# A change to a kernel

A Trainium2 kernel in raw Bass. Each change is traced through the code before it is run; then its result is given, and at the end why.

## The inputs

From the reference program:

~~~python
kernel_name = 'mk_decoder_preln_d1_seqx_r4_5ef8a4'
~~~

The reference program's inputs, by name, type and shape:

~~~text
x: float32 [16, 256, 512]
ctx_2048: float32 [16, 256, 512]
L0_attn_wq: float32 [512, 512]
L0_attn_wk: float32 [32, 512]
L0_attn_wv: float32 [32, 512]
L0_attn_wo: float32 [512, 512]
L0_attn_k_compress_w: float32 [8, 32]
L0_attn_v_compress_w: float32 [8, 32]
L0_attn_k_decompress_w: float32 [32, 8]
L0_attn_v_decompress_w: float32 [32, 8]
L0_xattn_w: float32 [512]
L0_xattn_u: float32 [512]
L0_ffn_w_gate: float32 [2048, 512]
L0_ffn_w_up: float32 [2048, 512]
L0_ffn_w_down: float32 [512, 2048]
L0_ffn_ln_weight: float32 [2048]
~~~

## The kernel

This version passes the check below.

~~~python
import numpy as np
import concourse.bass as bass
from concourse import mybir
from concourse.alu_op_type import AluOpType as ALU
fp32 = mybir.dt.float32
bf16 = mybir.dt.bfloat16
ACT = mybir.ActivationFunctionType
AX = mybir.AxisListType
B, S, D = 16, 256, 512
H, HD, MLA = 16, 32, 8
I = 2048
P = 128
NT = S // P
NC = D // P
NI = I // P
BLK = 64
QW = 3 * BLK
QE = HD + 1
QP = 3 * QE
SUM = HD + 1
ROUNDS = 2 * NC
FN = 512
NF = I // FN
MAGIC = 12582912.0
LN_EPS, RMS_EPS, QUANT_EPS, SUM_EPS = 1e-5, 1e-6, 1e-5, 1e-8
U_BOUND = 80.0
class Steps:
    def __init__(self, nc, name, engine, known, unit=1, once=False):
        self.name, self.engine, self.unit = name, engine, unit
        self.sem = nc.alloc_semaphore("s_" + name)
        self.steps, self.per_run = known.get(name, ({}, 1))
        self.base = 0 if once else unit * self.per_run
        if self.base:
            engine.sem_inc(self.sem, self.base)
        self.found, self.n, self.i, self.waited, self.most = {}, 0, 0, {}, 0
    def begin(self, i):
        self.i, self.n, self.waited = i, 0, {}
    def resume(self, i):
        self.i, self.waited = i, {}
    def done(self, instruction, label):
        self.n += 1
        self.found[label] = self.n
        self.most = max(self.most, self.n)
        instruction.then_inc(self.sem, self.unit)
    def _wait(self, other, k, back):
        rel = k - back * other.per_run
        if self.waited.get(other.name, -10**9) >= rel:
            return
        self.waited[other.name] = rel
        value = (other.i * other.per_run + rel) * other.unit + other.base
        if not isinstance(value, int) or value > other.base:
            self.engine.wait_ge(other.sem, value)
    def after(self, other, label, back=0):
        self._wait(other, other.steps.get(label, 0), back)
    def own(self):
        self._wait(self, self.n, 0)
    def earlier(self, other):
        self._wait(other, 0, 0)
    def ended(self, other, runs):
        self.engine.wait_ge(other.sem, runs * other.per_run * other.unit + other.base)
    def carry(self, spare):
        self.engine.memset(spare, 0.0)
def build(nc, a, out, scratch, kv_scratch, known):
    def sb(name, shape, dt=fp32):
        return nc.alloc_sbuf_tensor(name, shape, dt)
    ident = sb("ident", [P, P])
    ident_bf = sb("ident_bf", [P, P], bf16)
    cos_q = sb("cos_q", [P, NT, HD])
    sin_q = sb("sin_q", [P, NT, HD])
    rope_kv = sb("rope_kv", [3 * HD, S])
    blend = sb("blend", [P, NT * H * 2])
    minus_half = sb("minus_half", [P, 2])
    ln_eps = sb("ln_eps", [P, 2])
    spare = sb("spare", [P, 1])
    warm = sb("warm", [P, 1])
    wq_sb = sb("wq_sb", [P, NC, D])
    wo_sb = sb("wo_sb", [P, NC, D])
    wkv_sb = sb("wkv_sb", [P, NC, 3 * HD])
    squeeze = sb("squeeze", [3 * HD, 2 * MLA])
    grow_k = sb("grow_k", [2 * MLA, P])
    grow_v = sb("grow_v", [2 * MLA, HD])
    w_up_gate = sb("w_up_gate", [P, 2, NC, I], bf16)
    w_down = sb("w_down", [P, NI, D], bf16)
    lnw = sb("lnw", [P, I])
    wu = sb("wu", [P, 2, NC])
    wkv_s = sb("wkv_s", [P, 8, NC])
    decay_tab = sb("decay_tab", [P, NC, S])
    bonus_tab = sb("bonus_tab", [P, NC, S])
    abs_sums = sb("abs_sums", [P, 3, NC])
    abs_sum = sb("abs_sum", [P, 3])
    abs_tot = sb("abs_tot", [P, 3])
    w_mean = sb("w_mean", [P, 3])
    w_scale = sb("w_scale", [P, 3])
    ext = sb("ext", [P, 4, B])
    ext1 = sb("ext1", [P, 4])
    ext_all = sb("ext_all", [P, 4])
    grid = sb("grid", [P, 3, 2])
    wide = sb("wide", [P, 3, NC * S])
    xT, heads_T = [wide[:, k, :].rearrange("p (c s) -> p c s", c=NC) for k in (0, 1)]
    q_stack = wide[:, 1:3, :].rearrange("p k n -> p (k n)").bitcast(bf16).rearrange("p (h s) -> p h s", h=H)
    k_stack = sb("k_stack", [P, S], bf16)
    k_row = sb("k_row", [P, 2])
    k_shift = sb("k_shift", [P, 1])
    k_scale = sb("k_scale", [P, 1])
    ctx_b = sb("ctx_b", [P, NT, D])
    kv_b = sb("kv_b", [P, S + NT * HD])
    v_q = kv_b[:, S:].rearrange("p (t e) -> p t e", t=NT)
    v_win = sb("v_win", [P, NT, 3, SUM])
    prob = sb("prob", [P, 2, NT, 2, QW])
    rec = sb("rec", [P, NT * H * 2])
    tok = sb("tok", [P, NT, D])
    att_all = sb("att_all", [P, NT * H * 2 * SUM])
    att = att_all[:, :].rearrange("p (n e) -> p n e", e=SUM)
    q_rope, q_sin = [att_all[:, k * NT * H * QE:(k + 1) * NT * H * QE].rearrange("p (t h e) -> p t h e", t=NT, e=QE)
                     for k in (0, 1)]
    q_parts = [flat[:, 0:H * QP // 2].bitcast(bf16).rearrange("p (h n e) -> p h n e", h=H, n=3)
               for flat in (tok[:, :, :].rearrange("p t d -> p (t d)"),
                            prob[:, :, :, :, :].rearrange("p a b c q -> p (a b c q)"))]
    x1 = sb("x1", [P, NT, D])
    sums = sb("sums", [P, 4 * NC * S + 2 * NC * (S + 1)])
    E, Ev, G, Gv = [sums[:, k * NC * S:(k + 1) * NC * S].rearrange("p (c s) -> p c s", c=NC) for k in range(4)]
    num_state, den_state = [
        sums[:, 4 * NC * S + k * NC * (S + 1):4 * NC * S + (k + 1) * NC * (S + 1)]
        .rearrange("p (c s) -> p c s", c=NC) for k in (0, 1)]
    tok_f = sb("tok_f", [P, NT, D])
    amax = sb("amax", [P, 2, NT])
    q_tok = sb("q_tok", [P, NT, D], bf16)
    x2_new = sb("x2_new", [P, NT, D])
    x2 = sb("x2", [P, NT, D])
    qT = sb("qT", [P, NC, S], bf16)
    deq = sb("deq", [P, 2, NT])
    gated = sb("gated", [P, 2, FN])
    hid = sb("hid", [P, 2, FN])
    hid_w = sb("hid_w", [P, NT, I])
    hid_q = sb("hid_q", [P, NT, I], bf16)
    hid_T = sb("hid_T", [P, NT, NI, P], bf16)
    fs = sb("fs", [P, NT, NF + 8])
    def placed(where, at, n):
        return where[:, at:at + n]
    steps_t = x2_new[:, 0, :].rearrange("p (n s) -> p n s", n=2)
    x_in = [placed(sums, u * NT * D, NT * D).rearrange("p (t d) -> p t d", t=NT) for u in (0, 1)]
    xn_in = [placed(sums, (2 + u) * NT * D, NT * D).rearrange("p (t d) -> p t d", t=NT) for u in (0, 1)]
    xT_in = [placed(sums, (4 + u) * NC * S, NC * S).rearrange("p (c s) -> p c s", c=NC) for u in (0, 1)]
    roped_kv = [placed(att_all, u * S, S)[0:3 * HD, :] for u in (0, 1)]
    small_kv = [placed(att_all, (2 + u) * S, S)[0:2 * MLA, :] for u in (0, 1)]
    kv_raw = [placed(att_all, 4 * S + u * (S + NT * HD), S + NT * HD) for u in (0, 1)]
    stage = [hid_w[:, 0, :], hid_w[:, 1, :], hid_T[:, :, :, :].rearrange("p t c s -> p (t c s)").bitcast(fp32)]
    ln_stats = {n: (sb(f"stats_{n}", [P, NT, 6]), sb(f"mv_{n}", [P, NT, 2]), sb(f"rstd_{n}", [P, NT]))
                for n in ("u0", "u1", "att", "wkv")}
    bank = [nc.alloc_psum_tensor(f"bank{k}", [P, 512], fp32) for k in range(8)]
    bank_bf = [bank[k][:, :].bitcast(bf16) for k in range(8)]
    def in_bank(k, c):
        return bank[k][:, :].rearrange("p (c s) -> p c s", c=c)
    every = []
    def steps(name, engine, unit=1, once=False):
        every.append(Steps(nc, name, engine, known, unit, once))
        return every[-1]
    te, ve, se, ge, sy = nc.tensor, nc.vector, nc.scalar, nc.gpsimd, nc.sync
    pe_const = steps("const_pe", te)
    first_ld, ld = steps("first_loads", se, 16, True), steps("const_loads", ge, 16, True)
    wv, wa, wg = [steps("const_" + n, e, once=True) for n, e in (("dve", ve), ("act", se), ("pool", ge))]
    for dst, src in ((ident, "ident"), (rope_kv, "rope_kv"), (squeeze, "squeeze"), (grow_k, "grow_k"),
                     (grow_v, "grow_v")):
        first_ld.done(se.dma_start(dst.ap(), a[src]), src)
    first_ld.done(se.dma_start(wkv_sb[:, :, :], a["wkvT"].rearrange("(c p) n -> p c n", p=P)), "wkvT")
    for dst, src in ((ident_bf, "ident_bf"), (cos_q, "cos_q"), (sin_q, "sin_q"), (blend, "blend"),
                     (wu, "wu"), (k_row, "k_row")):
        ld.done(ge.dma_start(dst.ap(), a[src]), src)
    for dst, src in ((wq_sb, "wqT"), (wo_sb, "woT")):
        ld.done(ge.dma_start(dst[:, :, :], a[src].rearrange("(c p) n -> p c n", p=P)), src)
    ld.done(ge.dma_start(steps_t, a["steps_t"]), "steps_t")
    ld.done(ge.dma_start(lnw[:, :], a["lnw"].to_broadcast([P, I])), "lnw")
    wv.done(ve.memset(minus_half[:, :], -0.5), "half")
    wv.done(ve.memset(ln_eps[:, :], LN_EPS), "eps")
    wv.done(ve.memset(ext[:, :, :], -3.0e38), "no_ext")
    wg.after(wv, "eps")
    for e in (te, ve, se):
        e.wait_ge(first_ld.sem, first_ld.base + 16 * first_ld.per_run)
    kd = [steps(f"keys_load{u}", sy, 16) for u in (0, 1)]
    ks = [steps(f"keys_store{u}", se, 16) for u in (0, 1)]
    kr = [steps(f"keys_raw{u}", se, 16) for u in (0, 1)]
    kf, kfg = steps("keys_norm_dve", ve), steps("keys_norm_pool", ge)
    kp, kv, ka = steps("keys_pe", te), steps("keys_dve", ve), steps("keys_act", se)
    front, back_ = (*kd, kf, kfg), (*ks, *kr, kp, kv, ka)
    both = (0, 1)
    def keys_load(j):
        for s in front:
            s.begin(j)
        for u in both:
            kd[u].after(kf, f"norm{u}", back=1)
            kd[u].done(sy.dma_start(x_in[u], a["x"][j * 2 + u].rearrange("(t p) d -> p t d", p=P)), "x")
    def keys_norm():
        for u in both:
            st, mv, rs = ln_stats[f"u{u}"]
            kf.after(kd[u], "x")
            kf.after(kfg, f"rstd{u}", back=1)
            for t in range(NT):
                kf.done(ve.bn_stats(st[:, t, :], x_in[u][:, t, :]), "bn")
            kf.own()
            kf.carry(spare[:, :])
            for t in range(NT):
                kf.done(ve.bn_aggr(mv[:, t, :], st[:, t, :]), f"mv{u}")
            kfg.after(kf, f"mv{u}")
            kfg.after(kf, f"norm{u}", back=1)
            kfg.done(ge.tensor_tensor(rs[:, :], mv[:, :, 1], ln_eps[:, :], op=ALU.add), "var")
            kfg.own()
            kfg.done(ge.tensor_tensor(rs[:, :], rs[:, :], minus_half[:, :], op=ALU.pow), f"rstd{u}")
    def keys_apply():
        for u in both:
            st, mv, rs = ln_stats[f"u{u}"]
            kf.after(kfg, f"rstd{u}")
            kf.after(kp, f"xT{u}", back=0 if kp.n else 1)
            for t in range(NT):
                kf.done(ve.tensor_scalar(xn_in[u][:, t, :], x_in[u][:, t, :], mv[:, t, 0:1],
                                         rs[:, t:t + 1], ALU.subtract, ALU.mult), f"norm{u}")
    def keys_transpose(ahead):
        for u in both:
            kp.after(kf, f"norm{u}", back=ahead)
            kp.after(ka, f"xT{u}", back=1)
            for c in range(NC):
                for t in range(NT):
                    last = te.transpose(in_bank(4 * u + c // 2, 2)[:, c % 2, t * P:(t + 1) * P],
                                        xn_in[u][:, t, c * P:(c + 1) * P], ident[:, :])
                if c % 2:
                    kp.done(last, f"xT{u}" if c > 2 else f"half{u}")
        for u in both:
            ka.after(ks[u], "xT", back=1)
            ka.after(kp, f"kv{u}", back=1)
            for n, label in ((0, f"half{u}"), (1, f"xT{u}")):
                ka.after(kp, label)
                ka.done(se.copy(xT_in[u][:, 2 * n:2 * n + 2, :], in_bank(4 * u + n, 2)), label)
    def keys_project(j):
        for u in both:
            ks[u].after(ka, f"xT{u}")
            ks[u].done(se.dma_start(scratch[j * 2 + u], xT_in[u]), "xT")
            kp.after(ka, f"xT{u}")
            kp.after(kv, f"min{u}", back=1)
            for c in range(NC):
                last = te.matmul(bank[4 * u + 2][0:3 * HD, 0:S], wkv_sb[:, c, :], xT_in[u][:, c, :],
                                 start=c == 0, stop=c == NC - 1)
            kp.done(last, f"kv{u}")
        for u in both:
            kv.after(kp, f"kv{u}")
            kv.done(ve.tensor_tensor(roped_kv[u], bank[4 * u + 2][0:3 * HD, 0:S], rope_kv[:, :], op=ALU.mult),
                    f"roped{u}")
            kp.after(kv, f"roped{u}")
            kp.done(te.matmul(bank[4 * u + 3][0:2 * MLA, 0:S], squeeze[:, :], roped_kv[u], start=True, stop=True),
                    f"small{u}")
            ka.after(kp, f"small{u}")
            ka.done(se.copy(small_kv[u], bank[4 * u + 3][0:2 * MLA, 0:S]), f"small{u}")
    def keys_raw(j):
        for u in both:
            kp.after(ka, f"small{u}")
            kp.done(te.matmul(bank[4 * u + 2][:, 0:S], grow_k[:, :], small_kv[u], start=True, stop=True), f"k{u}")
            for t in range(NT):
                last = te.matmul(bank[4 * u + 3][:, t * HD:(t + 1) * HD], small_kv[u][:, t * P:(t + 1) * P],
                                 grow_v[:, :], start=t == 0, stop=True, skip_group_check=True)
            kp.done(last, f"v{u}")
        for u in both:
            b = j * 2 + u
            kv.after(kr[u], "raw", back=1)
            for n, (src, dst, rows) in enumerate(((bank[4 * u + 2][:, 0:S], kv_raw[u][:, 0:S], HD),
                                                  (bank[4 * u + 3][:, 0:NT * HD], kv_raw[u][:, S:], P))):
                kv.after(kp, "kv"[n] + f"{u}")
                kv.after(wv, "no_ext")
                kv.done(ve.tensor_copy(dst, src), f"raw{u}")
                kv.done(ve.tensor_reduce(ext[0:rows, 2 * n, bass.ds(b, 1)], src[0:rows], AX.X, ALU.max), "max")
                kv.done(ve.tensor_reduce(ext[0:rows, 2 * n + 1, bass.ds(b, 1)], src[0:rows], AX.X, ALU.min,
                                         negate=True), f"min{u}")
    def keys_store(j):
        for u in both:
            kr[u].after(kv, f"raw{u}")
            kr[u].done(se.dma_start(kv_scratch[j * 2 + u], kv_raw[u]), "raw")
    mats = [a["wgT"].rearrange("(c p) n -> c p n", p=P), a["wuT"].rearrange("(c p) n -> c p n", p=P),
            a["wdT"].rearrange("(k c p) n -> k p c n", p=P, c=NI // NC)]
    stage_as_loaded = [stage[0], stage[1], stage[2].rearrange("p (c n) -> p c n", n=D)]
    md, td = [[steps(f"{n}_loads{m}", sy, 16) for m in range(3)] for n in ("mean", "tern")]
    ma, ta, tv = steps("mean_act", se), steps("tern_act", se), steps("tern_dve", ve)
    def mean_load(m, k):
        md[m].after(ma, f"abs{m}", back=1)
        md[m].done(sy.dma_start(stage_as_loaded[m], mats[m][k]), "load")
    def mean_sum(m, k):
        ma.after(md[m], "load")
        ma.done(se.activation(stage[m], stage[m], ACT.Abs, accum_out=abs_sums[:, m, bass.ds(k, 1)]), f"abs{m}")
    def tern_load(m, k):
        td[m].after(tv, f"clip{m}", back=1)
        td[m].done(sy.dma_start(stage_as_loaded[m], mats[m][k]), "load")
    def tern_scale(m):
        ta.after(td[m], "load")
        ta.done(se.activation(stage[m], stage[m], ACT.Copy, scale=w_scale[:, m:m + 1]), f"scaled{m}")
    def tern_round(m, k):
        tv.after(ta, f"scaled{m}")
        tv.done(ve.tensor_scalar(stage[m], stage[m], MAGIC, MAGIC, ALU.add, ALU.subtract), f"round{m}")
        dst = w_up_gate[:, m, k, :] if m < 2 else \
            w_down[:, :, :].rearrange("p (k c) n -> p k (c n)", k=NC)[:, k, :]
        tv.own()
        tv.done(ve.tensor_scalar(dst, stage[m], 1.0, -1.0, ALU.min, ALU.max), f"clip{m}")
    def keys_run(j, k, second, ahead):
        for s in front:
            s.begin(j)
        for s in back_:
            s.begin(j)
        for s in (*td, ta, tv) if second else (*md, ma):
            s.begin(k)
        if ahead:
            keys_load(j + 1)
        for m in range(3):
            (tern_load if second else mean_load)(m, k)
        keys_transpose(int(ahead))
        keys_project(j)
        if ahead:
            keys_norm()
        if ahead:
            keys_apply()
        keys_raw(j)
        for m in range(3):
            if second:
                tern_scale(m)
                tern_round(m, k)
            else:
                mean_sum(m, k)
        keys_store(j)
    keys_load(0)
    keys_norm()
    keys_apply()
    with nc.Fori(0, NC) as j:
        keys_run(j, j, False, True)
    sc = {n: wkv_s[:, k, :] for k, n in enumerate(("grow", "neg_grow", "decay", "u", "h", "neg_h"))}
    for s in (wv, wa, pe_const):
        s.ended(ld, 1)
    w_, u_ = wu[:, 0, :], wu[:, 1, :]
    wv.done(ve.tensor_scalar(sc["grow"], w_, 0.0, None, ALU.max), "grow")
    wv.own()
    wv.done(ve.tensor_scalar(sc["neg_grow"], sc["grow"], -1.0, None, ALU.mult), "neg_grow")
    wv.done(ve.tensor_scalar(sc["decay"], w_, 0.0, None, ALU.min), "min")
    wv.done(ve.tensor_scalar(sc["u"], u_, U_BOUND, -U_BOUND, ALU.min, ALU.max), "u")
    wv.own()
    wv.done(ve.tensor_scalar(sc["h"], sc["u"], 0.5, None, ALU.mult), "h")
    wv.done(ve.tensor_scalar(sc["neg_h"], sc["u"], -0.5, None, ALU.mult), "neg_h")
    wv.done(ve.memset(v_win[:, :, :, :], 0.0), "v0")
    wv.own()
    wv.done(ve.memset(v_win[0:BLK, :, 0, HD:SUM], 1.0), "v1")
    wv.done(ve.memset(v_win[:, :, 1, HD:SUM], 1.0), "v2")
    wv.done(ve.memset(v_win[BLK:P, :, 2, HD:SUM], 1.0), "v3")
    wa.after(wv, "v3")
    wa.done(se.activation(sc["decay"], sc["decay"], ACT.Exp), "decay")
    for c in range(NC):
        wa.done(se.activation(decay_tab[:, c, :], steps_t[:, 0, :], ACT.Exp, scale=sc["neg_grow"][:, c:c + 1],
                              bias=sc["neg_h"][:, c:c + 1]), "decay_tab")
        wa.done(se.activation(bonus_tab[:, c, :], steps_t[:, 1, :], ACT.Exp, scale=sc["neg_grow"][:, c:c + 1],
                              bias=sc["h"][:, c:c + 1]), "bonus_tab")
    wv.ended(ma, NC)
    wv.done(ve.tensor_reduce(abs_sum[:, :], abs_sums[:, :, :], AX.X, ALU.add), "abs_sum")
    wg.after(wv, "abs_sum")
    wg.done(ge.partition_all_reduce(abs_tot[:, :], abs_sum[:, :], P, bass.bass_isa.ReduceOp.add), "abs_tot")
    wv.after(wg, "abs_tot")
    wv.done(ve.tensor_scalar(w_mean[:, :], abs_tot[:, :], 1.0 / (I * D), QUANT_EPS, ALU.mult, ALU.max), "mean")
    wv.own()
    wv.done(ve.reciprocal(w_scale[:, :], w_mean[:, :]), "w_scale")
    wa.after(wv, "w_scale")
    td[0].ended(ma, NC)
    last_run = B // 2 - 1
    with nc.Fori(NC, last_run) as j:
        keys_run(j, j - NC, True, True)
    keys_run(last_run, last_run - NC, True, False)
    gv, gg = steps("grid_dve", ve), steps("grid_pool", ge)
    gv.ended(kv, B // 2)
    gv.done(ve.tensor_reduce(ext1[:, :], ext[:, :, :], AX.X, ALU.max), "ext1")
    gg.after(gv, "ext1")
    gg.done(ge.partition_all_reduce(ext_all[:, :], ext1[:, :], P, bass.bass_isa.ReduceOp.max), "ext")
    gv.after(gg, "ext")
    both_ext = ext_all[:, :].rearrange("p (n m) -> p m n", m=2)
    gv.done(ve.tensor_tensor(grid[:, 0, :], both_ext[:, 0, :], both_ext[:, 1, :], op=ALU.add), "range")
    gv.own()
    gv.done(ve.tensor_scalar(grid[:, 0, :], grid[:, 0, :], 1.0 / 255.0, None, ALU.mult), "scale")
    gv.done(ve.tensor_scalar(grid[:, 2, :], both_ext[:, 1, :], -1.0, None, ALU.mult), "min")
    gv.own()
    gv.done(ve.reciprocal(grid[:, 1, :], grid[:, 0, :]), "inv")
    gv.done(ve.tensor_scalar(k_scale[:, :], grid[:, 0, 0:1], float(1.0 / np.sqrt(HD)), None, ALU.mult), "k_scale")
    gv.own()
    gv.done(ve.tensor_scalar(k_shift[:, :], grid[:, 2, 0:1], grid[:, 1, 0:1], 128.0, ALU.mult, ALU.add), "shift")
    gv.own()
    m_xT, m_x, m_ctx, m_kv = [steps(n, sy, 16) for n in ("load_xT", "load_x", "load_ctx", "load_kv")]
    pe, dve, act, pool = [steps("att_" + n, e) for n, e in (("pe", te), ("dve", ve), ("act", se), ("pool", ge))]
    wpe, wdve, wact, wpool = [steps("wkv_" + n, e) for n, e in (("pe", te), ("dve", ve), ("act", se), ("pool", ge))]
    fpe, fdve, fact, fpool = [steps("ffn_" + n, e) for n, e in (("pe", te), ("dve", ve), ("act", se), ("pool", ge))]
    f_out = [steps(f"store{t}", sy, 16) for t in range(NT)]
    att_steps = (m_xT, m_x, m_ctx, m_kv, pe, dve, act, pool)
    hand = steps("hand_x2", sy, 16)
    wkv_steps = (wpe, wdve, wact, wpool, hand)
    ffn_steps = (fpe, fdve, fact, fpool, *f_out)
    for s in (pe, act, pool, m_xT, dve):
        s.ended(kv, B // 2)
        s.ended(ka, B // 2)
        s.ended(kp, B // 2)
        for u in (0, 1):
            s.ended(ks[u], B // 2)
            s.ended(kr[u], B // 2)
    def table(on, function):
        on.own()
        on.done(se.activation(warm[:, :], ln_eps[:, 0:1], function), "table")
    def row_sums(on, key, src, t):
        on.done(ve.bn_stats(ln_stats[key][0][:, t, :], src[:, t, :]), "bn")
    def row_stats(on, pool_on, key):
        st, mv, rs = ln_stats[key]
        on.own()
        on.carry(spare[:, :])
        for t in range(NT):
            on.done(ve.bn_aggr(mv[:, t, :], st[:, t, :]), "mv")
        pool_on.after(on, "mv")
        pool_on.done(ge.tensor_tensor(rs[:, :], mv[:, :, 1], ln_eps[:, :], op=ALU.add), "var")
        pool_on.own()
        pool_on.done(ge.tensor_tensor(rs[:, :], rs[:, :], minus_half[:, :], op=ALU.pow), "rstd")
    def normalise(on, pool_on, key, src, dst, label):
        st, mv, rs = ln_stats[key]
        on.after(pool_on, "rstd")
        for t in range(NT):
            on.done(ve.tensor_scalar(dst[:, t, :], src[:, t, :], mv[:, t, 0:1], rs[:, t:t + 1],
                                     ALU.subtract, ALU.mult), label)
    def att_loads(b):
        m_xT.after(pe, "q1", back=1)
        m_xT.done(sy.dma_start(xT, scratch[b]), "xT")
        m_kv.after(pe, f"pv{ROUNDS - 1}", back=1)
        m_kv.done(sy.dma_start(kv_b[:, :], kv_scratch[b]), "kv")
        m_ctx.after(pe, "ctxT", back=1)
        m_ctx.done(sy.dma_start(ctx_b[:, :, :], a["ctx"][b].rearrange("(t p) d -> p t d", p=P)), "ctx")
    def att_load_x(b):
        m_x.after(wdve, "x2_1")
        m_x.done(sy.dma_start(x1[:, :, :], a["x"][b].rearrange("(t p) d -> p t d", p=P)), "x")
    def att_queries(t):
        pe.after(m_xT, "xT")
        pe.after(act, "exp1", back=1)
        for c in range(NC):
            last = te.matmul(bank[2 + t][:, :], xT[:, c, t * P:(t + 1) * P], wq_sb[:, c, :],
                             start=c == 0, stop=c == NC - 1)
        pe.done(last, f"q{t}")
    def att_grid():
        dve.after(m_kv, "kv")
        dve.after(pe, f"pv{ROUNDS - 1}", back=1)
        parts = ((0, kv_b[:, 0:S]), (1, kv_b[:, S:]))
        for n, x in parts:
            dve.done(ve.tensor_scalar(x, x, grid[:, 2, n:n + 1], grid[:, 1, n:n + 1],
                                      ALU.subtract, ALU.mult), "steps")
        dve.own()
        dve.done(ve.tensor_scalar(kv_b[:, :], kv_b[:, :], MAGIC, MAGIC, ALU.add, ALU.subtract), "round")
        dve.own()
        dve.done(ve.tensor_scalar(kv_b[:, :], kv_b[:, :], 0.0, 255.0, ALU.max, ALU.min), "clip")
        dve.own()
        dve.done(ve.tensor_scalar(k_stack[0:QP, :], kv_b[0:QP, 0:S], k_row[0:QP, 0:1], k_row[0:QP, 1:2],
                                  ALU.mult, ALU.add), "k")
        for part, lo, hi in ((0, 0, BLK), (1, 0, P), (2, BLK, P)):
            dve.done(ve.tensor_scalar(v_win[lo:hi, :, part, 0:HD], v_q[lo:hi, :, :], grid[lo:hi, 0, 1:2],
                                      grid[lo:hi, 2, 1:2], ALU.mult, ALU.add), "v")
    def att_rope(t):
        half = HD // 2
        dve.after(pe, f"q{t}")
        dve.after(pe, "kT", back=1)
        q = bank[2 + t][:, :].rearrange("p (h e) -> p h e", e=HD)
        rope, rest = q_rope[:, t, :, 0:HD], q_sin[:, t]
        dve.done(ve.tensor_tensor(rope, q, cos_q[:, t:t + 1, :].to_broadcast([P, H, HD]), op=ALU.mult), "cos")
        for lo, hi in ((0, half), (half, HD)):
            dve.done(ve.tensor_tensor(
                rest[:, :, lo:hi], q[:, :, half - lo:half - lo + half],
                sin_q[:, t:t + 1, lo:hi].to_broadcast([P, H, half]), op=ALU.mult), f"sin{t}")
        dve.own()
        dve.done(ve.tensor_tensor(rope, rope, rest[:, :, 0:HD], op=ALU.add), "rope")
    def att_parts(t):
        rope, rest = q_rope[:, t, :, 0:HD], q_sin[:, t]
        dve.own()
        total = q_rope[:, t, :, HD]
        dve.done(ve.tensor_reduce(total, rope, AX.X, ALU.add), "total")
        dve.own()
        dve.done(ve.tensor_scalar(total, total, k_shift[:, :], None, ALU.mult), "total")
        dve.own()
        parts = [q_parts[t][:, :, n, :] for n in range(3)]
        dve.done(ve.tensor_copy(parts[0], q_rope[:, t]), "high")
        dve.own()
        dve.done(ve.tensor_tensor(rest, q_rope[:, t], parts[0], op=ALU.subtract), "rest")
        dve.own()
        dve.done(ve.tensor_copy(parts[1], rest), "middle")
        dve.own()
        dve.done(ve.tensor_tensor(parts[2], rest, parts[1], op=ALU.subtract), f"parts{t}")
    def att_queries_T(t):
        pe.after(dve, "Ev", back=1)
        pe.after(dve, f"parts{t}")
        act.after(pe, "wo1", back=1)
        for k in (0, 1):
            for n in range(H // 2):
                last = te.transpose(bank_bf[2 * t + k][0:QP, n * P:(n + 1) * P],
                                    q_parts[t][:, k * H // 2 + n].rearrange("p n e -> p (n e)"), ident_bf[:, :])
            pe.done(last, f"partsT{t}{k}")
            act.after(pe, f"partsT{t}{k}")
            act.done(se.copy(q_stack[0:QP, k * H // 2:(k + 1) * H // 2, t * P:(t + 1) * P],
                             bank_bf[2 * t + k][0:QP, :].rearrange("p (h s) -> p h s", s=P)), f"stack{t}")
    def scores(r):
        gp, i = divmod(r, NC)
        head = 2 * gp * NC + i
        for kt in range(NT):
            if r >= 2:
                pe.after(act, f"prob{r - 2}{kt}")
            else:
                pe.after(act, "stack1")
                pe.after(dve, "v")
            q = q_stack[0:QP, head:head + NC + 1:NC, kt * BLK:kt * BLK + QW]
            s = bank[2 * (r % 2) + kt][:, 0:2 * QW].rearrange("p (g q) -> p g q", g=2)
            pe.done(te.matmul(s, k_stack[0:QP, kt * P:(kt + 1) * P], q, start=True, stop=True), f"s{r}{kt}")
            if r >= 2:
                act.after(pe, f"pv{r - 2}")
            else:
                act.after(pe, f"pv{ROUNDS - 2 + r}", back=1)
            act.after(pe, f"s{r}{kt}")
            act.done(se.activation(prob[:, r % 2, kt, :, :], s, ACT.Sigmoid, scale=k_scale[:, :]),
                     f"prob{r}{kt}")
    def window_sums(r):
        gp, i = divmod(r, NC)
        pe.after(act, f"att{r - 1}") if r else pe.after(wact, "qT", back=1)
        pe.after(act, f"prob{r}1")
        o = bank[7][:, 0:NT * 2 * 2 * SUM].rearrange("p (t g s) -> p t g s", t=NT, g=2)
        first = True
        for g in range(2):
            pa, pb = prob[:, r % 2, 0, g, :], prob[:, r % 2, 1, g, :]
            for lo, hi, t, p, q0, key_tile, parts, c0 in (
                    (0, P, 0, pa, 0, 0, (1, 3), 0),
                    (BLK, P, 0, pb, 0, 1, (0, 1), SUM),
                    (0, BLK, 1, pb, BLK, 1, (0, 2), 0),
                    (0, BLK, 1, pa, P, 0, (2, 3), 0),
                    (BLK, P, 1, pb, P, 1, (1, 3), 0)):
                last = te.matmul(
                    o[lo:hi, t, g, c0:c0 + SUM * (parts[1] - parts[0])], p[:, q0:q0 + hi - lo],
                    v_win[:, key_tile, parts[0]:parts[1], :].rearrange("p a e -> p (a e)"),
                    start=first, stop=True, skip_group_check=True)
                first = False
        pe.done(last, f"pv{r}")
        act.after(pe, f"pv{r}")
        hs = att[:, :, :].rearrange("p (t h s) e -> p t h (s e)", t=NT, h=H)
        for t in range(NT):
            act.done(se.copy(hs[:, t, 2 * gp * NC + i:(2 * gp + 1) * NC + i + 1:NC, :], o[:, t]), f"att{r}")
    def att_blend():
        dve.after(act, f"att{ROUNDS - 1}")
        row = att[:, :, HD]
        dve.done(ve.tensor_scalar(rec[:, :], row, SUM_EPS, None, ALU.add), "eps")
        dve.own()
        dve.done(ve.reciprocal(rec[:, :], rec[:, :]), "rec")
        dve.own()
        dve.done(ve.tensor_tensor(rec[:, :], rec[:, :], blend[:, :], op=ALU.mult), "weigh")
        dve.own()
        dve.done(ve.tensor_tensor(att[:, :, 0:HD], att[:, :, 0:HD],
                                  rec[:, :].unsqueeze(2).to_broadcast([P, NT * H * 2, HD]), op=ALU.mult), "win")
        dve.own()
        two = att[:, :, 0:HD].rearrange("p (n s) e -> p n s e", s=2)
        dve.after(pe, "kT", back=1)
        dve.done(ve.tensor_tensor(tok[:, :, :].rearrange("p t (h e) -> p (t h) e", e=HD), two[:, :, 0, :],
                                  two[:, :, 1, :], op=ALU.add), "att")
    def att_heads_T():
        pe.after(dve, "att")
        pe.after(fact, "hT11")
        for t in range(NT):
            for c in range(NC):
                last = te.transpose(in_bank(t, NC)[:, c, :], tok[:, t, c * P:(c + 1) * P], ident[:, :])
            pe.done(last, f"attT{t}")
            act.after(pe, f"attT{t}")
            act.done(se.copy(heads_T[:, :, t * P:(t + 1) * P], in_bank(t, NC)), f"attT{t}")
    def att_out():
        for t in range(NT):
            pe.after(act, f"attT{t}")
            for c in range(NC):
                last = te.matmul(bank[2 + t][:, :], heads_T[:, c, t * P:(t + 1) * P], wo_sb[:, c, :],
                                 start=c == 0, stop=c == NC - 1)
            pe.done(last, f"wo{t}")
        dve.after(m_x, "x")
        for t in range(NT):
            dve.after(pe, f"wo{t}")
            dve.done(ve.tensor_tensor(x1[:, t, :], bank[2 + t][:, :], x1[:, t, :], op=ALU.add), "x1")
            dve.own()
            row_sums(dve, "att", x1, t)
    def att_norm():
        row_stats(dve, pool, "att")
        dve.after(pe, "attT1")
        normalise(dve, pool, "att", x1, tok, "k_norm")
    def transposed(src, k0, label):
        for c in range(NC):
            for t in range(NT):
                last = te.transpose(in_bank(k0 + c // 2, 2)[:, c % 2, t * P:(t + 1) * P],
                                    src[:, t, c * P:(c + 1) * P], ident[:, :])
        pe.done(last, label)
    def att_context():
        pe.after(m_ctx, "ctx")
        transposed(ctx_b, 0, "ctxT")
    def att_exp():
        pe.after(dve, "k_norm")
        transposed(tok, 2, "kT")
        act.after(pe, "kT")
        act.after(wpool, "y")
        for k in (0, 1):
            act.done(se.activation(E[:, 2 * k:2 * k + 2, :], in_bank(2 + k, 2), ACT.Exp), f"exp{k}")
        dve.after(pe, "ctxT")
        dve.after(wpe, "yT1")
        for k in (0, 1):
            dve.after(act, f"exp{k}")
            dve.done(ve.tensor_tensor(Ev[:, 2 * k:2 * k + 2, :], in_bank(k, 2), E[:, 2 * k:2 * k + 2, :],
                                      op=ALU.mult), "Ev")
    def wkv_weights(k):
        label, dst, src, by = (("G", G, E, decay_tab), ("Gv", Gv, Ev, decay_tab), ("F", E, E, bonus_tab),
                               ("Fv", Ev, Ev, bonus_tab))[k]
        wpool.after(dve, "Ev", back=1)
        wpool.after(wdve, "state", back=1)
        if k == 2:
            wpool.own()
        wpool.done(ge.tensor_tensor(dst[:, :, :], src[:, :, :], by[:, :, :], op=ALU.mult), label)
    def wkv_scan():
        wdve.own()
        for state in (den_state, num_state):
            wdve.done(ve.memset(state[:, :, 0:1], 0.0), "zero")
        for state, src, label in ((den_state, G, "G"), (num_state, Gv, "Gv")):
            wdve.after(wpool, label)
            for c in range(NC):
                wdve.done(ve.tensor_tensor_scan(state[:, c, 1:S + 1],
                                                sc["decay"][:, c:c + 1].to_broadcast([P, S]), src[:, c, :],
                                                0.0, ALU.mult, ALU.add), "state")
    def wkv_add():
        wdve.own()
        wdve.after(wpool, "Fv")
        wdve.done(ve.tensor_tensor(E[:, :, :], E[:, :, :], den_state[:, :, 0:S], op=ALU.add), "den")
        wpool.after(wdve, "state")
        wpool.own()
        wpool.done(ge.tensor_tensor(Ev[:, :, :], Ev[:, :, :], num_state[:, :, 0:S], op=ALU.add), "num")
    def wkv_divide(c0):
        cs = slice(c0, c0 + NC // 2)
        wdve.own()
        wdve.done(ve.reciprocal(E[:, cs, :], E[:, cs, :]), f"inv{c0}")
        wpool.after(wdve, f"inv{c0}")
        wpool.own()
        wpool.done(ge.tensor_tensor(Ev[:, cs, :], Ev[:, cs, :], E[:, cs, :], op=ALU.mult), "y")
    def wkv_residual(t):
        k = 6 - t
        wpe.after(wpool, "y")
        wpe.after(*((fact, "hT01") if t else (fact, f"silu1{NF - 1}")))
        for c in range(NC):
            last = te.transpose(in_bank(k, NC)[:, c, :], Ev[:, c, t * P:(t + 1) * P], ident[:, :])
        wpe.done(last, f"yT{t}")
        wdve.after(wpe, f"yT{t}")
        wdve.after(dve, "x1", back=1)
        wdve.after(hand, "x2", back=1)
        wdve.done(ve.tensor_tensor(x2_new[:, t, :], bank[k][:, :], x1[:, t, :], op=ALU.add), f"x2_{t}")
    def wkv_norm():
        wdve.own()
        for t in range(NT):
            row_sums(wdve, "wkv", x2_new, t)
        row_stats(wdve, wpool, "wkv")
    def wkv_quantise():
        wdve.after(wpe, "qT", back=1)
        normalise(wdve, wpool, "wkv", x2_new, tok_f, "f_norm")
        wdve.own()
        am, inv = amax[:, 0, :], amax[:, 1, :]
        wdve.done(ve.tensor_reduce(am, tok_f[:, :, :], AX.X, ALU.max, apply_absolute_value=True), "amax")
        wdve.own()
        wdve.done(ve.tensor_scalar(am, am, QUANT_EPS, None, ALU.max), "clip")
        wdve.own()
        wdve.done(ve.reciprocal(inv, am), "inv")
        wdve.after(fdve, f"qscale{NT - 1}")
        wdve.after(fact, f"silu{NT - 1}{NF - 1}")
        for n in range(2):
            wdve.done(ve.tensor_scalar(deq[:, n, :], am, w_mean[:, n:n + 1], 1.0 / 127.0, ALU.mult, ALU.mult), "deq")
        wdve.own()
        wdve.done(ve.tensor_scalar(inv, inv, 127.0, None, ALU.mult), "scale")
        wdve.own()
        for t in range(NT):
            wdve.done(ve.tensor_scalar(tok_f[:, t, :], tok_f[:, t, :], inv[:, t:t + 1], None, ALU.mult), "scaled")
        wdve.own()
        for t in range(NT):
            wdve.done(ve.tensor_scalar(q_tok[:, t, :], tok_f[:, t, :], MAGIC, MAGIC, ALU.add, ALU.subtract), "q")
    def wkv_q_T(att_on):
        wpe.after(wdve, "q")
        if att_on:
            wpe.after(act, f"att{ROUNDS - 1}")
        both_t = bank_bf[7].rearrange("p (c s) -> p c s", c=NC)
        for t in range(NT):
            for c in range(NC):
                last = te.transpose(both_t[:, c, t * P:(t + 1) * P], q_tok[:, t, c * P:(c + 1) * P], ident_bf[:, :])
        wpe.done(last, "qT")
        wact.after(wpe, "qT")
        wact.after(fpe, f"u{NT - 1}{NF - 1}")
        wact.done(se.copy(qT[:, :, :], both_t), "qT")
    def wkv_hand_over():
        for t in range(NT):
            hand.after(f_out[t], "y")
        hand.after(wdve, "x2_1")
        hand.done(sy.dma_start(x2[:, :, :], x2_new[:, :, :]), "x2")
    def ffn_bank(k):
        if k >= 3:
            t, n = divmod((k - 3) // 2, NF)
            fpe.after(*((fdve, f"h{t}{n}") if (k - 3) % 2 else (fact, f"silu{t}{n}")))
        else:
            fpe.after(*((fdve, "out0"), (fact, "hT01"), (fdve, "out1"))[k], back=1)
        return 4 + k % 3
    def ffn_squares(t, n):
        fact.after(fdve, f"h{t}{n}")
        fact.done(se.activation(gated[:, n % 2, :], hid[:, n % 2, :], ACT.Square,
                                accum_out=fs[:, t, n:n + 1]), f"sq{t}{n}")
    def ffn_up(t, chunks, lag):
        def before(n):
            return (f"{t}{n - 2}", 0) if n >= 2 else (f"{1 - t}{n + 2}", 1 - t)
        for n in chunks:
            cols = slice(n * FN, (n + 1) * FN)
            used_by, back = before(n)
            fpe.after(wact, "qT", back=lag)
            used = []
            for m in (0, 1):
                used.append(ffn_bank(2 * (NF * t + n) + m))
                for c in range(NC):
                    last = te.matmul(bank[used[m]][:, :], qT[:, c, t * P:(t + 1) * P], w_up_gate[:, m, c, cols],
                                     start=c == 0, stop=c == NC - 1)
                fpe.done(last, f"{'gu'[m]}{t}{n}")
            gb, ub = used
            fact.after(fpe, f"g{t}{n}")
            fact.after(fact, f"sq{used_by}", back=back)
            fact.after(wdve, "deq", back=lag)
            fact.done(se.activation(gated[:, n % 2, :], bank[gb][:, :], ACT.Silu, scale=deq[:, 0, t:t + 1]),
                      f"silu{t}{n}")
            if n != chunks[0]:
                ffn_squares(t, n - 1)
            fdve.after(fpe, f"u{t}{n}")
            fdve.after(fact, f"silu{t}{n}")
            fdve.after(fact, f"sq{used_by}", back=back)
            fdve.after(fpool, f"z{used_by}", back=back)
            fdve.done(ve.tensor_tensor(hid[:, n % 2, :], bank[ub][:, :], gated[:, n % 2, :], op=ALU.mult),
                      f"h{t}{n}")
            fpool.after(fdve, f"h{t}{n}")
            fpool.after(fdve, f"q{t}", back=1)
            fpool.done(ge.tensor_tensor(hid_w[:, t, cols], hid[:, n % 2, :], lnw[:, cols], op=ALU.mult),
                       f"z{t}{n}")
    ffn_col = [{n: fs[:, t, NF + k:NF + k + 1] for k, n in enumerate(
        ("am", "ms", "rstd", "norm", "top", "inv", "qscale", "deq"))} for t in range(NT)]
    def ffn_peak(t):
        col, up = ffn_col[t], deq[:, 1, t:t + 1]
        fdve.after(fact, f"sq{t}{NF - 1}")
        fdve.done(ve.tensor_reduce(col["ms"], fs[:, t, 0:NF], AX.X, ALU.add), "ss")
        fdve.own()
        fdve.done(ve.tensor_scalar(col["ms"], col["ms"], up, up, ALU.mult, ALU.mult), "ms")
        fdve.own()
        fdve.done(ve.tensor_scalar(col["ms"], col["ms"], 1.0 / I, RMS_EPS, ALU.mult, ALU.add), f"ms{t}")
        fpool.after(fdve, f"ms{t}")
        fpool.done(ge.tensor_tensor(col["rstd"], col["ms"], minus_half[:, 0:1], op=ALU.pow), f"rstd{t}")
        fdve.after(fpool, f"z{t}{NF - 1}")
        fdve.done(ve.tensor_reduce(col["am"], hid_w[:, t, :], AX.X, ALU.max, apply_absolute_value=True), "am")
    def ffn_norm(t):
        col = ffn_col[t]
        fdve.own()
        fdve.after(fpool, f"rstd{t}")
        fdve.done(ve.tensor_scalar(col["norm"], col["rstd"], deq[:, 1, t:t + 1], None, ALU.mult), "norm")
        fdve.own()
        fdve.done(ve.tensor_scalar(col["top"], col["am"], col["norm"], QUANT_EPS, ALU.mult, ALU.max), "top")
        fdve.own()
        fdve.done(ve.reciprocal(col["inv"], col["top"]), "inv")
        fdve.done(ve.tensor_scalar(col["deq"], col["top"], w_mean[:, 2:3], 1.0 / 127.0, ALU.mult, ALU.mult), "deq")
        fdve.own()
        fdve.done(ve.tensor_scalar(col["inv"], col["inv"], 127.0, None, ALU.mult), "inv127")
        fdve.own()
        fdve.done(ve.tensor_scalar(col["qscale"], col["inv"], col["norm"], None, ALU.mult), f"qscale{t}")
    def ffn_quantise(t):
        fdve.own()
        fdve.done(ve.tensor_scalar(hid_w[:, t, :], hid_w[:, t, :], ffn_col[t]["qscale"], None, ALU.mult), "scaled")
        fdve.own()
        fdve.after(fpe, "hT11", back=1)
        fdve.done(ve.tensor_scalar(hid_q[:, t, :], hid_w[:, t, :], MAGIC, MAGIC, ALU.add, ALU.subtract), f"q{t}")
    def ffn_hidden_T(t, att_on):
        half = NI // 2
        if t == 0:
            fpe.after(fdve, f"h1{NF - 1}")
        elif att_on:
            fpe.after(act, f"prob{ROUNDS - 2}1")
        fpe.after(fdve, f"q{t}")
        for k in range(2):
            b = (4 if t == 0 else 0) + k
            for c in range(half):
                src = hid_q[:, t, (k * half + c) * P:(k * half + c + 1) * P]
                last = te.transpose(bank_bf[b][:, c * P:(c + 1) * P], src, ident_bf[:, :])
            fpe.done(last, f"hT{t}{k}")
            fact.after(fpe, f"hT{t}{k}")
            fact.after(fpe, f"down{t}", back=1)
            fact.done(se.copy(hid_T[:, t, k * half:(k + 1) * half, :],
                              bank_bf[b].rearrange("p (c s) -> p c s", c=half)), f"hT{t}{k}")
    def ffn_down(t, wkv_on):
        half = NI // 2
        if t and wkv_on:
            fpe.after(wdve, "x2_0")
        for c in range(NI):
            fpe.after(fact, f"hT{t}{c // half}")
            last = te.matmul(bank[(4, 6)[t]][:, :], hid_T[:, t, c, :], w_down[:, c, :],
                             start=c == 0, stop=c == NI - 1)
        fpe.done(last, f"down{t}")
    def ffn_out(b, t):
        fdve.after(fpe, f"down{t}")
        fdve.after(hand, "x2", back=1)
        fdve.done(ve.scalar_tensor_tensor(x2[:, t, :], bank[(4, 6)[t]][:, :], ffn_col[t]["deq"], x2[:, t, :],
                                          op0=ALU.mult, op1=ALU.add), f"out{t}")
        f_out[t].after(fdve, f"out{t}")
        f_out[t].done(sy.dma_start(out[b].rearrange("(t p) d -> t p d", p=P)[t], x2[:, t, :]), "y")
    def run(i, att_on=True, wkv_on=True, ffn_on=True, ahead_on=True):
        for s in att_steps:
            s.begin(i)
        for s in wkv_steps:
            s.begin(i - 1)
        for s in ffn_steps:
            s.resume(i - 2)
        def part(on, f, *args):
            if on:
                f(*args)
        def sums(r):
            part(att_on, window_sums, r)
            if r + 2 < ROUNDS:
                part(att_on, scores, r + 2)
        part(att_on, att_loads, i)
        part(att_on, att_grid)
        part(att_on, att_queries, 0)
        part(wkv_on, wkv_weights, 0)
        part(att_on, att_rope, 0)
        part(ffn_on, ffn_up, 0, (3,), 1)
        part(att_on, att_parts, 0)
        part(wkv_on, wkv_weights, 1)
        part(att_on, att_queries, 1)
        part(att_on, att_rope, 1)
        part(ffn_on, ffn_squares, 0, 3)
        part(ffn_on, ffn_up, 1, (0,), 1)
        part(wkv_on, wkv_weights, 2)
        part(att_on, att_parts, 1)
        part(ffn_on, ffn_squares, 1, 0)
        part(ffn_on, ffn_up, 1, (1,), 1)
        part(wkv_on, wkv_weights, 3)
        part(ffn_on, ffn_peak, 0)
        part(att_on, att_queries_T, 0)
        part(ffn_on, ffn_squares, 1, 1)
        part(ffn_on, ffn_up, 1, (2,), 1)
        part(att_on, att_queries_T, 1)
        part(ffn_on, ffn_norm, 0)
        part(ffn_on, ffn_up, 1, (3,), 1)
        if att_on:
            table(act, ACT.Sigmoid)
        part(att_on, scores, 0)
        part(att_on, scores, 1)
        part(ffn_on, ffn_squares, 1, 2)
        part(ffn_on, ffn_squares, 1, 3)
        part(ffn_on, ffn_quantise, 0)
        sums(0)
        part(wkv_on, wkv_scan)
        part(wkv_on, wkv_add)
        sums(1)
        part(ffn_on, ffn_hidden_T, 0, att_on)
        part(wkv_on, wkv_divide, 0)
        sums(2)
        part(wkv_on, wkv_divide, NC // 2)
        part(ffn_on, ffn_down, 0, wkv_on)
        sums(3)
        part(ffn_on, ffn_peak, 1)
        part(ffn_on, ffn_out, i - 2, 0)
        sums(4)
        part(wkv_on, wkv_residual, 0)
        part(ffn_on, ffn_norm, 1)
        sums(5)
        part(wkv_on, wkv_residual, 1)
        part(att_on, att_load_x, i)
        part(ffn_on, ffn_quantise, 1)
        part(wkv_on, wkv_norm)
        sums(6)
        sums(7)
        part(att_on, att_blend)
        part(ffn_on, ffn_hidden_T, 1, att_on)
        part(ffn_on, ffn_down, 1, wkv_on)
        part(att_on, att_heads_T)
        part(wkv_on, wkv_quantise)
        part(ffn_on, ffn_out, i - 2, 1)
        part(wkv_on, wkv_hand_over)
        part(att_on, att_out)
        part(wkv_on, wkv_q_T, att_on)
        if ahead_on:
            for s in ffn_steps:
                s.begin(i - 1)
            table(fact, ACT.Silu)
        part(att_on, att_context)
        part(att_on, att_norm)
        part(ahead_on, ffn_up, 0, (0, 1), 0)
        if att_on:
            table(act, ACT.Exp)
        part(att_on, att_exp)
        part(ahead_on, ffn_squares, 0, 1)
        part(ahead_on, ffn_up, 0, (2,), 0)
        part(ahead_on, ffn_squares, 0, 2)
    run(0, wkv_on=False, ffn_on=False, ahead_on=False)
    for s in (fpe, fdve, fact, fpool):
        s.ended(tv, NC)
    run(1, ffn_on=False)
    with nc.Fori(2, B) as i:
        run(i)
    run(B, att_on=False)
    run(B + 1, att_on=False, wkv_on=False, ahead_on=False)
    for t in range(NT):
        f_out[t].ended(f_out[t], B)
    return {s.name: (s.found, max(s.most, 1)) for s in every}
def tables():
    inv_freq = (1.0 / 10000.0 ** (np.arange(0, HD, 2, dtype=np.float32) / HD)).astype(np.float32)
    freqs = np.outer(np.arange(S, dtype=np.float32), inv_freq).astype(np.float32)
    emb = np.concatenate([freqs, freqs], -1)
    cos, sin = np.cos(emb), np.sin(emb)
    signed = np.concatenate([-sin[:, :HD // 2], sin[:, HD // 2:]], -1)
    alpha = np.linspace(0.0, 1.0, BLK, dtype=np.float32)
    block = np.concatenate([np.zeros(BLK, np.float32), alpha, alpha, alpha])
    blend = np.stack([1 - block, block], -1).reshape(NT, P, 1, 2).repeat(H, 2)
    t = np.arange(S, dtype=np.float32)
    return {
        "ident": np.eye(P, dtype=np.float32),
        "ident_bf": np.eye(P).astype(mybir.dt.np(bf16)),
        "cos_q": cos.reshape(NT, P, HD).transpose(1, 0, 2),
        "sin_q": signed.reshape(NT, P, HD).transpose(1, 0, 2),
        "rope_kv": np.concatenate([cos.T, signed.T, np.ones((HD, S), np.float32)]),
        "blend": blend.transpose(1, 0, 2, 3).reshape(P, NT * H * 2),
        "k_row": np.array([(0, 1) if p % QE == HD else (1, -128) for p in range(P)], np.float32),
        "steps_t": np.stack([t, np.maximum(t - 1, 0)])[None].repeat(P, 0),
    }
def kernel(**inputs):
    import concourse.bacc as bacc
    from concourse.bass_utils import run_bass_kernel_spmd
    g = {k: np.asarray(v) for k, v in inputs.items()}
    wk, kc, vc = g["L0_attn_wk"], g["L0_attn_k_compress_w"], g["L0_attn_v_compress_w"]
    kd, vd = g["L0_attn_k_decompress_w"], g["L0_attn_v_decompress_w"]
    half = HD // 2
    squeeze = np.zeros((3 * HD, 2 * MLA), np.float32)
    squeeze[0:HD, 0:MLA] = kc.T
    squeeze[HD:2 * HD, 0:MLA] = kc.T
    squeeze[2 * HD:, MLA:] = vc.T
    grow_k = np.zeros((2 * MLA, P), np.float32)
    grow_v = np.zeros((2 * MLA, HD), np.float32)
    for n in range(3):
        grow_k[0:MLA, n * QE:n * QE + HD] = kd.T
    grow_v[MLA:, :] = vd.T
    arrays = {
        **tables(),
        "x": g["x"], "ctx": g["ctx_2048"],
        "wqT": g["L0_attn_wq"].T, "woT": g["L0_attn_wo"].T,
        "wkvT": np.concatenate([wk, wk[half:], wk[:half], g["L0_attn_wv"]]).T,
        "squeeze": squeeze, "grow_k": grow_k, "grow_v": grow_v,
        "wu": np.stack([g["L0_xattn_w"].reshape(NC, P).T, g["L0_xattn_u"].reshape(NC, P).T], 1),
        "wgT": g["L0_ffn_w_gate"].T, "wuT": g["L0_ffn_w_up"].T, "wdT": g["L0_ffn_w_down"].T,
        "lnw": g["L0_ffn_ln_weight"].reshape(1, I),
    }
    arrays = {f"in_{k}": np.ascontiguousarray(v) for k, v in arrays.items()}
    known = {}
    for _ in range(2):
        nc = bacc.Bacc("TRN2", target_bir_lowering=False, num_devices=1)
        a = {k[3:]: nc.dram_tensor(k, v.shape, mybir.dt.from_np(v.dtype), kind="ExternalInput").ap()
             for k, v in arrays.items()}
        out = nc.dram_tensor("out", (B, S, D), fp32, kind="ExternalOutput").ap()
        scratch = nc.dram_tensor("x_norm_T", (B, P, NC, S), fp32).ap()
        kv_scratch = nc.dram_tensor("k_v_raw", (B, P, S + NT * HD), fp32).ap()
        known = build(nc, a, out, scratch, kv_scratch, known)
    r = run_bass_kernel_spmd(nc, [arrays], core_ids=[0])
    return r.results[0]["out"]
~~~

## The check

Each version is built for the chip and then run in the instruction-level simulator with its race detector on. The run must end, and the outputs must be finite and agree with the reference within bounds. A version can fail by a data race, a semaphore race, a deadlock, NaN or inf, wrong values, a read of memory that it has not written, or a refusal by the build. The simulator fills memory that was never written with NaN and refuses most reads of bytes that still belong to an earlier tile.

## Change 1, to the kernel above

~~~diff
--- before.py
+++ after.py
@@ -480,18 +480,22 @@
         dve.done(ve.tensor_copy(parts[1], rest), "middle")
         dve.own()
         dve.done(ve.tensor_tensor(parts[2], rest, parts[1], op=ALU.subtract), f"parts{t}")
-    def att_queries_T(t):
-        pe.after(dve, "Ev", back=1)
+    def att_stack(t, k):
+        act.after(pe, f"partsT{t}{k}")
+        act.after(pe, "wo1", back=1)
+        act.done(se.copy(q_stack[0:QP, k * H // 2:(k + 1) * H // 2, t * P:(t + 1) * P],
+                         bank_bf[2 * t + k][0:QP, :].rearrange("p (h s) -> p h s", s=P)), f"stack{t}{k}")
+    def att_queries_T(t, wkv_on):
+        if wkv_on:
+            pe.after(wdve, "Ev")
         pe.after(dve, f"parts{t}")
-        act.after(pe, "wo1", back=1)
         for k in (0, 1):
             for n in range(H // 2):
                 last = te.transpose(bank_bf[2 * t + k][0:QP, n * P:(n + 1) * P],
                                     q_parts[t][:, k * H // 2 + n].rearrange("p n e -> p (n e)"), ident_bf[:, :])
             pe.done(last, f"partsT{t}{k}")
-            act.after(pe, f"partsT{t}{k}")
-            act.done(se.copy(q_stack[0:QP, k * H // 2:(k + 1) * H // 2, t * P:(t + 1) * P],
-                             bank_bf[2 * t + k][0:QP, :].rearrange("p (h s) -> p h s", s=P)), f"stack{t}")
+            if t == 0:
+                att_stack(t, k)
     def scores(r):
         gp, i = divmod(r, NC)
         head = 2 * gp * NC + i
@@ -499,8 +503,11 @@
             if r >= 2:
                 pe.after(act, f"prob{r - 2}{kt}")
             else:
-                pe.after(act, "stack1")
                 pe.after(dve, "v")
+            for t in range(NT):
+                pe.after(act, f"stack{t}{gp}")
+            if r == 1:
+                pe.after(act, "stack11")
             q = q_stack[0:QP, head:head + NC + 1:NC, kt * BLK:kt * BLK + QW]
             s = bank[2 * (r % 2) + kt][:, 0:2 * QW].rearrange("p (g q) -> p g q", g=2)
             pe.done(te.matmul(s, k_stack[0:QP, kt * P:(kt + 1) * P], q, start=True, stop=True), f"s{r}{kt}")
@@ -593,16 +600,17 @@
         act.after(wpool, "y")
         for k in (0, 1):
             act.done(se.activation(E[:, 2 * k:2 * k + 2, :], in_bank(2 + k, 2), ACT.Exp), f"exp{k}")
-        dve.after(pe, "ctxT")
-        dve.after(wpe, "yT1")
+    def wkv_value():
+        wdve.after(pe, "ctxT", back=1)
+        wdve.after(wpe, "yT1", back=1)
         for k in (0, 1):
-            dve.after(act, f"exp{k}")
-            dve.done(ve.tensor_tensor(Ev[:, 2 * k:2 * k + 2, :], in_bank(k, 2), E[:, 2 * k:2 * k + 2, :],
-                                      op=ALU.mult), "Ev")
+            wdve.after(act, f"exp{k}", back=1)
+            wdve.done(ve.tensor_tensor(Ev[:, 2 * k:2 * k + 2, :], in_bank(k, 2), E[:, 2 * k:2 * k + 2, :],
+                                       op=ALU.mult), "Ev")
     def wkv_weights(k):
         label, dst, src, by = (("G", G, E, decay_tab), ("Gv", Gv, Ev, decay_tab), ("F", E, E, bonus_tab),
                                ("Fv", Ev, Ev, bonus_tab))[k]
-        wpool.after(dve, "Ev", back=1)
+        wpool.after(wdve, "Ev")
         wpool.after(wdve, "state", back=1)
         if k == 2:
             wpool.own()
@@ -812,6 +820,9 @@
                 part(att_on, scores, r + 2)
         part(att_on, att_loads, i)
         part(att_on, att_grid)
+        part(wkv_on, wkv_value)
+        part(ffn_on, ffn_up, 0, (2,), 1)
+        part(ffn_on, ffn_squares, 0, 2)
         part(att_on, att_queries, 0)
         part(wkv_on, wkv_weights, 0)
         part(att_on, att_rope, 0)
@@ -828,12 +839,14 @@
         part(ffn_on, ffn_up, 1, (1,), 1)
         part(wkv_on, wkv_weights, 3)
         part(ffn_on, ffn_peak, 0)
-        part(att_on, att_queries_T, 0)
+        part(att_on, att_queries_T, 0, wkv_on)
         part(ffn_on, ffn_squares, 1, 1)
         part(ffn_on, ffn_up, 1, (2,), 1)
-        part(att_on, att_queries_T, 1)
+        part(att_on, att_queries_T, 1, wkv_on)
+        part(att_on, att_stack, 1, 0)
         part(ffn_on, ffn_norm, 0)
         part(ffn_on, ffn_up, 1, (3,), 1)
+        part(att_on, att_stack, 1, 1)
         if att_on:
             table(act, ACT.Sigmoid)
         part(att_on, scores, 0)
@@ -883,8 +896,6 @@
             table(act, ACT.Exp)
         part(att_on, att_exp)
         part(ahead_on, ffn_squares, 0, 1)
-        part(ahead_on, ffn_up, 0, (2,), 0)
-        part(ahead_on, ffn_squares, 0, 2)
     run(0, wkv_on=False, ffn_on=False, ahead_on=False)
     for s in (fpe, fdve, fact, fpool):
         s.ended(tv, NC)
~~~

### Trace

1. The hunks in order.
 - `att_queries_T`: the ACT copies become `att_stack(t, k)`, with labels `stack{t}{k}`. Touches PSUM banks 0..3 and `q_stack`. The PE wait on `dve` "Ev" of the last run becomes `wdve` "Ev" of this run, only when `wkv_on`.
 - `scores`: waits on `stack{t}{gp}`, plus "stack11" at r = 1.
 - `att_exp`: loses the Ev multiply, which becomes `wkv_value`, counted on `wdve`. Touches banks 0, 1, E and Ev.
 - `wkv_weights`: waits `wdve` "Ev", no back.
 - `run`: `wkv_value`, `ffn_up(0,(2,),1)` and `ffn_squares(0,2)` now follow `att_grid`.
 - `run`: `att_stack(1,0)` precedes `ffn_norm(0)`; `att_stack(1,1)` follows `ffn_up(1,(3,))`.
 - `run` tail: chunk 2 and its squares leave.

2. Indices of `wkv_value`. In run i, `att_steps` begin at i and `wkv_steps` at i-1. `wdve.after(pe, "ctxT", back=1)` and `act` "exp{k}" back=1 name batch i-1, the batch whose E and context lie in E and banks 0, 1. `wpe` "yT1" back=1 names batch i-2, the last reader of the old Ev. Run 1: `wpe.i` is 0, so the value falls below the base and `_wait` emits nothing, which is right as no yT exists. Middle run 5: ctxT and exp of batch 4, yT1 of batch 3. Run 16: batch 15 with attention off; `begin(16)` is still called, so the values resolve. Run 0 and run 17 skip it. Sixteen values for sixteen batches.

3. Does anything overwrite banks 0, 1 before the later read? PE work between `att_context` of run i-1 and run i's `att_queries_T`: `att_exp` transposes into 2, 3; `ffn_up` uses 4..6; `att_queries` writes 2, 3 after exp1. The first new writer is `att_queries_T(0)`, and `pe.after(wdve, "Ev")` stands before its transposes. With `wdve.i` = i-1 and label Ev at its last count (2), both halves have been read.

4. Run 16 has attention off, so that wait is absent, yet `ffn_hidden_T(1, False)` writes banks 0, 1. Is it ordered after Ev's bank read? Earlier on the PE queue, `wkv_residual` does `wpe.after(wpool, "y")`. y follows G on Pool, and G waited `wdve` "Ev". The PE sequencer held at y, so the later transposes are behind Ev. Closed through y. In run 0 there is no Ev, and the `ended` waits cover the keys phase.

5. E and Ev as SBUF. In run i `att_exp` writes E after `wpool` "y" of batch i-1; y follows that batch's F, Fv and divide, and transitively Ev. `wkv_weights` at k = 0..3 waits for Ev of its own run, and Ev itself waited on exp1, so G reads finished E and Gv finished Ev. F overwrites E only after `wpool.own()` and after Ev's read. The in-place y write to Ev is followed by yT1, which the next Ev awaits. E's reciprocal on the Vector engine precedes y, hence exp, hence the next Ev read: semaphores order it, not queue position.

6. Does another line still name `dve` "Ev"? Its two users, `att_queries_T` and `wkv_weights`, both changed. `dve` loses two steps, but labels and `per_run` are re-found in the first build and passed as `known`. The lost waits of `dve` on "ctxT", "yT1" and "exp" return on the same Vector queue through `wdve`. `att_rope` still has its own kT back=1 before `tok` is overwritten through `q_parts[0]`.

7. Chunk 2. Tail of run i: `begin(i-1)`, chunks 0 and 1, with sq00 inside and sq01 after. Run i+1: `resume(i-1)`, keeping n, then chunk 2, sq02, chunk 3. Lag 1 there: `wact.i` and `wdve.i` are i, so qT and deq resolve to batch i-1, the FFN's batch. `before(2)` gives "00", back 0; sq00 and z00 exist. Banks: k = 4 → 5, waiting h00; k = 5 → 6, waiting silu01. Chunk 3 still finds sq01 and z01, and chunk (1,0) waits sq02, which now precedes it.
 First trip: run 1 lays chunks 0, 1; run 2 resumes 0. Last: run 16's tail begins 15; run 17 resumes 15, with `wact.i` = 16 back 1, batch 15. qT and deq are rewritten only after u13 and silu13, later than chunk 2. Counts agree.

8. Stack copies. `act.after(pe, f"partsT{t}{k}")` comes first, so `wo1` back=1 is suppressed by `waited`. Is `q_stack`, which shares `wide` with `heads_T`, then unprotected? partsT is a later count on the same PE semaphore, and MATMULs complete in program order by the Trainium skill's page on TensorE. Reaching partsT implies the previous wo1 and all its score reads.

9. Scores. r = 0 reads heads 0, 4 and writes banks 0, 1; it waits stack00 and stack10. stack10 is the third count, so stack00 and stack01 have left banks 0, 1. ACT may still be reading bank 3 for stack11: the Trainium skill's PSUM page puts collisions on one bank × quadrant, and these banks differ. r = 1 writes banks 2, 3 and waits stack11. r = 4 has head 8, needing k = 1; stack11 is already behind. The `waited` filter drops only lower counts.

10. Could the ACT delay make a cycle? ACT order: stack10, silu13, stack11, sigmoid table. silu13 needs g13, issued on PE before `scores(0)`; its banks need h11 and silu12, both earlier. Scores then wait for stack11. DVE's h13 needs u13 and silu13, neither behind scores. At the start of a run, Ev needs exp1, issued in the prior tail and needing only the prior y and kT; chunk 2's PE work needs no Ev. No cycle appears.

11. Semaphores: each `Steps` keeps a single engine and unit increments, so no new wait is met by foreign increments. Operands stay legal: Ev's multiply takes one PSUM and one SBUF input on the Vector engine. No buffer is added.

12. Forecast: no fault found. The riskiest access is the delayed read of banks 0, 1 by `wkv_value`, closed by `pe.after(wdve, "Ev")` in ordinary runs and by `wpe.after(wpool, "y")` in run 16. The check should be met.

Verdict before the run: it passes the check (chance of passing: 88 in 100).

### Result

The version passed the check.

## Why change 1 passed

A near version failed with a data race:

~~~text
PsumBankConflict: PSUM bank conflict (core 0): PE WRITE(bank3) and the earlier Activation READ(bank3) both use PSUM bank 3, partitions 0-31, and nothing orders them: the earlier instruction is Activation instruction #123 and engine PE is only synchronized with Activation instructions through #122.
Prior Instruction I-1297 : ACT TensorCopy wait:S[s_att_pe]>=42 out=[dt.bfloat16@wide_set+4224:[[6144, 99], [256, 8], [1, 128]]] in=[dt.bfloat16@bank3_set:[[1024, 99], [1, 1024]]]  update:S[s_att_act]++1
[cut]
~~~

From that version to this one:

~~~diff
--- before.py
+++ after.py
@@ -507,4 +507,6 @@
             for t in range(NT):
                 pe.after(act, f"stack{t}{gp}")
+            if r == 1:
+                pe.after(act, "stack11")
             q = q_stack[0:QP, head:head + NC + 1:NC, kt * BLK:kt * BLK + QW]
             s = bank[2 * (r % 2) + kt][:, 0:2 * QW].rearrange("p (g q) -> p g q", g=2)
@@ -633,12 +635,7 @@
     def wkv_divide(c0):
         cs = slice(c0, c0 + NC // 2)
-        if c0:
-            wpool.after(wdve, "den")
-            for c in range(c0, NC):
-                wpool.done(ge.tensor_tensor(E[:, c, :], E[:, c, :], minus_half[:, 0:1].to_broadcast([P, S]), op=ALU.pow), f"inv{c0}")
-        else:
-            wdve.own()
-            wdve.done(ve.reciprocal(E[:, cs, :], E[:, cs, :]), f"inv{c0}")
-            wpool.after(wdve, f"inv{c0}")
+        wdve.own()
+        wdve.done(ve.reciprocal(E[:, cs, :], E[:, cs, :]), f"inv{c0}")
+        wpool.after(wdve, f"inv{c0}")
         wpool.own()
         wpool.done(ge.tensor_tensor(Ev[:, cs, :], Ev[:, cs, :], E[:, cs, :], op=ALU.mult), "y")
~~~

The easiest place to break is the PE write of banks 2 and 3 by `scores(1)`, since the change lets ACT empty bank 3 late through `att_stack(1, 1)`. In the old kernel the copies of one t shared a label, so `pe.after(act, "stack1")` named the last copy and covered all four. The new per-half waits `stack{t}{gp}` name only stack00 and stack10 at r = 0 and 1, because gp is 0. The line that closes it is `if r == 1: pe.after(act, "stack11")`.

The near version lacks those two lines. Its message names a PE write and an ACT read on bank 3. The wait `s_att_pe>=42` fixes the read: 36 steps per run as base, plus count 6 for partsT11, is run 0's stack11. FFN is off there, so stack10 immediately precedes it, fitting "only synchronized with Activation instructions through #122". The PE write, not named in full, is likely r = 1, kt = 1, on `bank[2 * (r % 2) + kt]`, which is bank 3.

The rule, from the message and the Trainium skill's PSUM page, is that two engines on one bank and quadrant must be ordered. The delayed Ev read of banks 0 and 1 is held by `pe.after(wdve, "Ev")`, and in run 16, where that wait is absent, by `wpe.after(wpool, "y")`.

The trace in hindsight. Step 9 decided it: "r = 1 writes banks 2, 3 and waits stack11" names the very wait whose absence failed in the near version. Recounts hold: Ev ends at `wdve` count 2, stack10 is the third ACT count, chunk 2 uses banks 5 and 6 behind h00 and silu01. Step 12 ranked banks 0 and 1 as the riskiest; the near version broke on bank 3, which step 9 had already closed. The pass settles for the simulator the doubts about run 16's missing Ev wait and about cycles through the delayed ACT copies; the chip was not run.

To carry over. When a shared completion label is split into finer ones so that a consumer can start sooner, check for each consumer both the data it reads and the PSUM banks it overwrites, since a late copy of other data may still be reading such a bank.
